# Reordered engine programs in the GNN and FFN loops, with a bank reassignment and a gelu residue moved between engines

A Trainium2 kernel in raw Bass, reviewed for correctness before it was run.

## The reference

~~~python
import numpy as np
import jax
import jax.numpy as jnp
def _softmax(x, axis=-1):
    return jax.nn.softmax(x, axis=axis)
def _gelu(x):
    return jax.nn.gelu(x, approximate=True)
def _silu(x):
    return jax.nn.silu(x)
def _sigmoid(x):
    return jax.nn.sigmoid(x)
def _layernorm(x, axis=-1, eps=1e-05):
    m = jnp.mean(x, axis=axis, keepdims=True)
    v = jnp.var(x, axis=axis, keepdims=True)
    return (x - m) / jnp.sqrt(v + eps)
def _scatter_add(tgt, idx, src, axis=0):
    return tgt.at[idx].add(src)
def _segment_sum(src, seg, n):
    return jax.ops.segment_sum(src, seg, n)
kernel_name = 'mk_adj_ffn_d1_adj_r2_748388'
def setup_inputs(seed: int=0):
    np.random.seed(seed)
    _w = jnp.asarray
    def _rec_inputs():
        import jax
        import jax.numpy as jnp
        _gk = jax.random.key(seed)
        x = -0.0001538 + 1 * jax.random.normal(jax.random.fold_in(_gk, 1), (128, 128, 384), jnp.float32)
        _a = jax.random.bernoulli(jax.random.fold_in(_gk, 2), 0.03125, (128, 128, 128))
        _af = _a.astype(jnp.float32)
        adj = _af
        return (x, adj)
    x, adj = _rec_inputs()
    def _L0_gnn_setup():
        import jax, jax.numpy as jnp
        import numpy as np
        LN_EPS = 1e-12
        def _digcn_forward(hidden_state, adjacency_matrix, Wl, bl, Ws, bs, Wr, br, ln_w, ln_b):
            B, S, D = hidden_state.shape
            temper = jnp.asarray(D, jnp.float32) ** 0.5
            i = jnp.arange(S)
            upper = (i[None, :] > i[:, None]).astype(hidden_state.dtype)
            lower = (i[None, :] < i[:, None]).astype(hidden_state.dtype)
            def layer(h, params):
                wl, b_l, ws, b_s, wr, b_r, g, beta = params
                u = jnp.einsum('bid,bjd->bij', h, h) / temper
                a = jax.nn.softmax(u, axis=-1)
                delta = a * adjacency_matrix
                attn = delta / (jnp.sum(delta, axis=-1, keepdims=True) + 1e-10)
                hl = h @ wl.T + b_l
                hs = h @ ws.T + b_s
                hr = h @ wr.T + b_r
                diag_a = jnp.diagonal(attn, axis1=1, axis2=2)
                ctx = jnp.einsum('bij,bjd->bid', attn * upper, hl) + diag_a[..., None] * hs + jnp.einsum('bij,bjd->bid', attn * lower, hr)
                mean = ctx.mean(-1, keepdims=True)
                var = ctx.var(-1, keepdims=True)
                o = (ctx - mean) / jnp.sqrt(var + LN_EPS) * g + beta
                return (jax.nn.relu(o), None)
            out, _ = jax.lax.scan(layer, hidden_state, (Wl, bl, Ws, bs, Wr, br, ln_w, ln_b))
            return out
        key = jax.random.key(seed)
        ks = jax.random.split(key, 6)
        B, S, D, L = (8, 512, 384, 2)
        scale = (1.0 / D) ** 0.5
        hidden_state = jax.random.normal(ks[0], (B, S, D), jnp.float32)
        adjacency_matrix = (jax.random.uniform(ks[1], (B, S, S)) < 0.05).astype(jnp.float32)
        Wl = jax.random.normal(ks[2], (L, D, D), jnp.float32) * scale
        Ws = jax.random.normal(ks[3], (L, D, D), jnp.float32) * scale
        Wr = jax.random.normal(ks[4], (L, D, D), jnp.float32) * scale
        bl = jnp.zeros((L, D), jnp.float32)
        bs = jnp.zeros((L, D), jnp.float32)
        br = jnp.zeros((L, D), jnp.float32)
        ln_w = jnp.ones((L, D), jnp.float32)
        ln_b = jnp.zeros((L, D), jnp.float32)
        return dict(hidden_state=hidden_state, adjacency_matrix=adjacency_matrix, Wl=Wl, bl=bl, Ws=Ws, bs=bs, Wr=Wr, br=br, ln_w=ln_w, ln_b=ln_b)
    _L0_gnn_all = _L0_gnn_setup()
    _L0_gnn_in = {k: v for k, v in _L0_gnn_all.items() if k in ('Wl', 'bl', 'Ws', 'bs', 'Wr', 'br', 'ln_w', 'ln_b')}
    del _L0_gnn_all
    def _L0_ffn_setup():
        import jax, jax.numpy as jnp
        import numpy as np
        H = 384
        R = 64
        E = 8
        B, S = (8, 1024)
        key = jax.random.key(seed)
        ks = jax.random.split(key, 10)
        s_in = 1.0 / np.sqrt(H)
        s_r = 1.0 / np.sqrt(R)
        return {'x': jax.random.normal(ks[0], (B, S, H), dtype=jnp.float32), 'enc_w': jax.random.uniform(ks[1], (H, R), jnp.float32, -s_in, s_in), 'enc_b': jax.random.uniform(ks[2], (R,), jnp.float32, -s_in, s_in), 'sw_w': jax.random.uniform(ks[3], (R, E), jnp.float32, -s_r, s_r), 'sw_b': jax.random.uniform(ks[4], (E,), jnp.float32, -s_r, s_r), 'w1': jax.random.uniform(ks[5], (E, H, R), jnp.float32, -s_in, s_in), 'b1': jax.random.uniform(ks[6], (E, R), jnp.float32, -s_in, s_in), 'w2': jax.random.uniform(ks[7], (E, R, H), jnp.float32, -s_r, s_r), 'b2': jax.random.uniform(ks[8], (E, H), jnp.float32, -s_r, s_r)}
    _L0_ffn_all = _L0_ffn_setup()
    _L0_ffn_in = {k: v for k, v in _L0_ffn_all.items() if k in ('enc_w', 'enc_b', 'sw_w', 'sw_b', 'w1', 'b1', 'w2', 'b2')}
    del _L0_ffn_all
    return {'x': x, 'adj': adj, 'L0_gnn_Wl': _L0_gnn_in['Wl'], 'L0_gnn_bl': _L0_gnn_in['bl'], 'L0_gnn_Ws': _L0_gnn_in['Ws'], 'L0_gnn_bs': _L0_gnn_in['bs'], 'L0_gnn_Wr': _L0_gnn_in['Wr'], 'L0_gnn_br': _L0_gnn_in['br'], 'L0_gnn_ln_w': _L0_gnn_in['ln_w'], 'L0_gnn_ln_b': _L0_gnn_in['ln_b'], 'L0_ffn_enc_w': _L0_ffn_in['enc_w'], 'L0_ffn_enc_b': _L0_ffn_in['enc_b'], 'L0_ffn_sw_w': _L0_ffn_in['sw_w'], 'L0_ffn_sw_b': _L0_ffn_in['sw_b'], 'L0_ffn_w1': _L0_ffn_in['w1'], 'L0_ffn_b1': _L0_ffn_in['b1'], 'L0_ffn_w2': _L0_ffn_in['w2'], 'L0_ffn_b2': _L0_ffn_in['b2']}
def reference(x, adj, L0_gnn_Wl, L0_gnn_bl, L0_gnn_Ws, L0_gnn_bs, L0_gnn_Wr, L0_gnn_br, L0_gnn_ln_w, L0_gnn_ln_b, L0_ffn_enc_w, L0_ffn_enc_b, L0_ffn_sw_w, L0_ffn_sw_b, L0_ffn_w1, L0_ffn_b1, L0_ffn_w2, L0_ffn_b2):
    import jax
    import jax.numpy as jnp
    def _L0_gnn_ref(hidden_state, adjacency_matrix, Wl, bl, Ws, bs, Wr, br, ln_w, ln_b):
        import jax, jax.numpy as jnp
        import numpy as np
        LN_EPS = 1e-12
        def _digcn_forward(hidden_state, adjacency_matrix, Wl, bl, Ws, bs, Wr, br, ln_w, ln_b):
            B, S, D = hidden_state.shape
            temper = jnp.asarray(D, jnp.float32) ** 0.5
            i = jnp.arange(S)
            upper = (i[None, :] > i[:, None]).astype(hidden_state.dtype)
            lower = (i[None, :] < i[:, None]).astype(hidden_state.dtype)
            def layer(h, params):
                wl, b_l, ws, b_s, wr, b_r, g, beta = params
                u = jnp.einsum('bid,bjd->bij', h, h) / temper
                a = jax.nn.softmax(u, axis=-1)
                delta = a * adjacency_matrix
                attn = delta / (jnp.sum(delta, axis=-1, keepdims=True) + 1e-10)
                hl = h @ wl.T + b_l
                hs = h @ ws.T + b_s
                hr = h @ wr.T + b_r
                diag_a = jnp.diagonal(attn, axis1=1, axis2=2)
                ctx = jnp.einsum('bij,bjd->bid', attn * upper, hl) + diag_a[..., None] * hs + jnp.einsum('bij,bjd->bid', attn * lower, hr)
                mean = ctx.mean(-1, keepdims=True)
                var = ctx.var(-1, keepdims=True)
                o = (ctx - mean) / jnp.sqrt(var + LN_EPS) * g + beta
                return (jax.nn.relu(o), None)
            out, _ = jax.lax.scan(layer, hidden_state, (Wl, bl, Ws, bs, Wr, br, ln_w, ln_b))
            return out
        return _digcn_forward(hidden_state, adjacency_matrix, Wl, bl, Ws, bs, Wr, br, ln_w, ln_b)
    def _L0_ffn_ref(x, enc_w, enc_b, sw_w, sw_b, w1, b1, w2, b2):
        import jax, jax.numpy as jnp
        import numpy as np
        H = 384
        R = 64
        E = 8
        B, S = (8, 1024)
        b, s, d = x.shape
        xt = x.reshape(-1, d)
        x_enc = xt @ enc_w + enc_b
        route_prob = jax.nn.softmax(x_enc @ sw_w + sw_b, axis=-1)
        route_prob_max = jnp.max(route_prob, axis=-1)
        routes = jnp.argmax(route_prob, axis=-1)
        onehot = jax.nn.one_hot(routes, E, dtype=xt.dtype)
        h = jnp.einsum('td,edr->ter', xt, w1) + b1[None]
        h = jax.nn.gelu(h, approximate=False)
        h = h * onehot[..., None]
        out = jnp.einsum('ter,erd->td', h, w2) + onehot @ b2
        out = out * route_prob_max[:, None]
        return out.reshape(b, s, d)
    x = x + _L0_gnn_ref(_layernorm(x, axis=-1), adj, L0_gnn_Wl, L0_gnn_bl, L0_gnn_Ws, L0_gnn_bs, L0_gnn_Wr, L0_gnn_br, L0_gnn_ln_w, L0_gnn_ln_b)
    x = x + _L0_ffn_ref(_layernorm(x, axis=-1), L0_ffn_enc_w, L0_ffn_enc_b, L0_ffn_sw_w, L0_ffn_sw_b, L0_ffn_w1, L0_ffn_b1, L0_ffn_w2, L0_ffn_b2)
    return x
_drawn_inputs = setup_inputs
def setup_inputs(seed=0):
    import zlib
    import numpy as np
    out = dict(_drawn_inputs(seed))
    spreads = {'L0_gnn_bl': (0.0, 0.1),
     'L0_gnn_bs': (0.0, 0.415),
     'L0_gnn_br': (0.0, 0.1),
     'L0_gnn_ln_w': (1.0, 0.2),
     'L0_gnn_ln_b': (0.0, 0.1)}
    factors = {'L0_ffn_enc_b': 8.0, 'L0_ffn_sw_b': 3.521, 'L0_ffn_b1': 31.552, 'L0_ffn_b2': 5.045}
    for name, (base, spread) in spreads.items():
        noise = np.random.default_rng([zlib.crc32(name.encode()), seed]).standard_normal(out[name].shape)
        drawn = base * np.exp(spread * noise) if base else spread * noise
        out[name] = jnp.asarray(drawn.astype(out[name].dtype))
    for name, factor in factors.items():
        out[name] = (out[name] * factor).astype(out[name].dtype)
    return out
~~~

## The kernel before

This version passed the check below.

Parts that the change does not touch are left out, as marked.

~~~python
from contextlib import ExitStack
import numpy as np
import concourse.bass as bass
from concourse import mybir
F32 = mybir.dt.float32
F32R = mybir.dt.float32r
ALU = mybir.AluOpType
ACT = mybir.ActivationFunctionType
AX_X = mybir.AxisListType.X
P = 128
LN_INPUT_EPS = 1e-5
LN_LAYER_EPS = 1e-12
DENOM_EPS = 1e-10
SWITCHED_OFF = float(2 ** 40)
SPLIT = 32
def build(nc, x, adj, Wl, bl, Ws, bs, Wr, br, ln_w, ln_b,
          enc_w, enc_b, sw_w, sw_b, w1, b1, w2, b2, out):
    B, S, D = x.shape
    L = Wl.shape[0]
    C = D // P
    E, _, R = w1.shape
    Q = E * R // P
    G = 4
    NG = B // G
    TOK = G * P
    assert S == P and D == C * P and L == 2 and E * R == Q * P and TOK == 512 and NG % 4 == 0 and B >= 8
    ctx = ExitStack()
    with ctx:
        def sb(name, shape, dt=F32, where=ctx):
            return where.enter_context(nc.sbuf_tensor(name, shape, dt))
        def sem(name):
            return ctx.enter_context(nc.semaphore(name))
        def per_layer(name):
            return [sem(f"{name}{l}") for l in range(L)]
        x1_dram = nc.dram_tensor("x1_scratch", [B, S, D], F32, kind="Internal").ap()
        bank = [ctx.enter_context(nc.psum_tensor(f"bank{k}", [P, 512], F32)) for k in range(8)]
# ... lines 37 to 51 left out
        BK = 2 * SPLIT + 3
# ... lines 53 to 57 left out
        with setup_ctx:
# ... lines 59 to 80 left out
            FFN_LOADS, CONST_LOADS = C + 1, 18
            with nc.Block() as block:
# ... lines 83 to 144 left out
                def _(act):
                    n = 0
                    for l in range(L):
                        for m in range(3):
                            for dc in range(C):
                                act.wait_ge(wT_done, n + 1)
                                act.copy(wT_hi[:, l, m, dc, :], bank[n % 2][:, 0:D]).then_inc(wT_hi_made, 1)
                                n += 1
                    act.wait_ge(ffn_in, 16 * FFN_LOADS)
# ... lines 154 to 159 left out
                def _(dve):
# ... lines 161 to 174 left out
                    for l in range(L):
                        for m in range(3):
                            for dc in range(C):
                                dve.wait_ge(wT_hi_made, n + 1)
                                dve.tensor_tensor(wT_lo[:, l, m, dc, :], bank[n % 2][:, 0:D],
                                                  wT_hi[:, l, m, dc, :].bitcast(F32),
                                                  ALU.subtract).then_inc(wT_lo_made, 1)
                                n += 1
                    dve.wait_ge(split_hi, 2)
# ... lines 184 to 208 left out
        with gnn_ctx:
# ... lines 210 to 253 left out
            ln1_bn_done, ln1_stats_done = sem("ln1_bn_done"), sem("ln1_stats_done")
            ln1_eps_added, ln1_rstd_done, ln1_scale_ready = sem("ln1_eps_added"), sem("ln1_rstd_done"), sem("ln1_scale_ready")
            h_ready, masks_ready = per_layer("h_ready"), per_layer("masks_ready")
            hT_done, hT_ready, hThi_ready, hTlo_ready = (per_layer(n) for n in (
# ... lines 258 to 264 left out
            deltaT_done, deltaThi_ready, deltaTlo_ready, sumsT_done, sumsT_ready = (per_layer(n) for n in (
                "deltaT_done", "deltaThi_ready", "deltaTlo_ready", "sumsT_done", "sumsT_ready"))
            agg_done, agghi_ready, agglo_ready = (per_layer(n) for n in ("agg_done", "agghi_ready", "agglo_ready"))
            self_done, self_ready, ctx_done, ctx_ready = (per_layer(n) for n in (
                "self_done", "self_ready", "ctx_done", "ctx_ready"))
            bn_done, stats_done, scaled_once, eps_added, rstd_done, scale_ready = (per_layer(n) for n in (
                "bn_done", "stats_done", "scaled_once", "eps_added", "rstd_done", "scale_ready"))
            centred, tail_done = per_layer("centred"), per_layer("tail_done")
            relu_done, x1_ready = sem("relu_done"), sem("x1_ready")
            hT_bank, score_bank, deltaT_bank, self_bank, ctx_bank = bank[0], bank[1], bank[2], bank[3], bank[4]
            agg_bank = bank[5:8]
            def unit(s, l):
                return None if isinstance(s, int) and not 0 <= s < B else (s, l)
            def half_steps(i):
                return ((unit(i, 0), unit(i - 2, 1), unit(i - 1, 0), unit(i - 1, 1)),
                        (unit(i - 1, 1), unit(i, 0), unit(i - 2, 1), unit(i + 1, 0)))
            def before(s, l):
                if l == 0:
                    return unit(s - 2, 1) or unit(s - 1, 0)
                return unit(s + 1, 0) or unit(s - 1, 1)
            FIRST, LAST = 3, B - 2
            def steps(eng, step):
# ... lines 287 to 292 left out
            with nc.Block() as block:
                @block.sync
                def _(sp):
# ... lines 296 to 307 left out
                    def step(i):
                        if unit(i + 1, 0):
                            load_x(i + 1)
                            load_adj(i + 1, 0)
                        if unit(i, 0):
                            load_adj(i, 1)
                        if unit(i - 2, 1):
                            sp.wait_ge(x1_ready, i - 1)
                            sp.dma_start(x1_dram[i - 2, :, :], x1_out[:]).then_inc(x1_stored, 16)
                        if unit(i - 1, 1):
                            load_residual(i - 1)
                    load_x(0)
# ... lines 320 to 323 left out
                def _(pe):
# ... lines 325 to 369 left out
                    def neighbour_sums(s, l):
# ... lines 371 to 374 left out
                        for c in range(C):
                            if before(s, l):
                                sb_, lb = before(s, l)
                                pe.wait_ge(agglo_ready[lb], C * sb_ + c + 1)
                            o = agg_bank[c][:, 0:2 * P]
                            hi, lo = h_hi[l][:, c * P:(c + 1) * P], h_lo[l][:, c * P:(c + 1) * P]
                            pe.matmul(o, hi, deltaT_hi[:], start=True, stop=False)
                            pe.matmul(o, hi, deltaT_lo[:], start=False, stop=False)
                            pe.matmul(o, lo, deltaT_hi[:], start=False, stop=True).then_inc(agg_done[l], 1)
                    def projection(s, l, chunks):
                        if 0 in chunks and before(s, l):
                            sb_, lb = before(s, l)
                            pe.wait_ge(ctx_ready[lb], sb_ + 1)
                        for c in chunks:
                            pe.wait_ge(agghi_ready[l], C * s + c + 1)
                            pe.wait_ge(agglo_ready[l], C * s + c + 1)
                            for side in range(2):
                                hi = agg_hi[:, c, side * P:(side + 1) * P]
                                lo = agg_lo[:, c, side * P:(side + 1) * P]
                                w_hi, w_lo = wT_hi[:, l, 2 * side, c, :], wT_lo[:, l, 2 * side, c, :]
                                pe.matmul(ctx_bank[:, 0:D], hi, w_hi, start=(c == 0 and side == 0), stop=False)
                                pe.matmul(ctx_bank[:, 0:D], hi, w_lo, start=False, stop=False)
                                pe.matmul(ctx_bank[:, 0:D], lo, w_hi, start=False, stop=False)
# ... lines 398 to 401 left out
                    def step(i):
                        for front, back, _, turned in half_steps(i):
                            if back:
                                projection(*back, range(0, 1))
                            if front:
                                scores(*front)
                            if back:
                                projection(*back, range(1, C))
                            if front:
                                turn_delta(*front)
                            if back:
                                biases(*back)
                            if front:
                                self_product(*front, range(0, 1))
# ... lines 416 to 425 left out
                def _(act):
# ... lines 427 to 441 left out
                    def relu(s, l):
                        act.wait_ge(tail_done[l], s + 1)
                        if l == 0:
# ... lines 445 to 448 left out
                            act.activation(h[1][:], normed[0][:], ACT.Relu).then_inc(h_ready[1], 1)
                        else:
                            if not isinstance(s, int) or s > 0:
                                act.wait_ge(x1_ready, s)
                            act.activation(relu_out[:], normed[1][:], ACT.Relu).then_inc(relu_done, 1)
                    def normalise_x(s):
# ... lines 455 to 459 left out
                        act.activation(h[0][:], x_in[:], ACT.Identity, bias=ln1_shift[:, 0:1],
                                       scale=ln1_scale[:, 0:1]).then_inc(h_ready[0], 1)
                    def exponentials(s, l):
                        act.wait_ge(negmax_ready[l], s + 1)
                        if before(s, l):
# ... lines 465 to 480 left out
                    def copy_agg(s, l):
# ... lines 482 to 484 left out
                        for c in range(C):
                            act.wait_ge(agg_done[l], C * s + c + 1)
                            act.copy(agg_hi[:, c, :], agg_bank[c][:, 0:2 * P]).then_inc(agghi_ready[l], 1)
                    def step(i):
                        for half, (front, back, tail, _) in enumerate(half_steps(i)):
                            if front:
                                copy_hT(*front)
                            if back:
                                self_weighting(*back)
                            if tail:
                                relu(*tail)
                            if half == 1 and unit(i + 1, 0):
                                normalise_x(i + 1)
                            if front:
                                exponentials(*front)
                                copy_deltaT(*front)
                                copy_sums(*front)
                                copy_agg(*front)
                    normalise_x(0)
                    steps(act, step)
                @block.vector
                def _(dve):
                    def x_stats(s):
                        dve.wait_ge(x_loaded, 16 * (s + 1))
                        dve.bn_stats(ln1_bn[:], x_in[:]).then_inc(ln1_bn_done, 1)
                        dve.wait_ge(ln1_bn_done, s + 1)
                        if not isinstance(s, int) or s > 0:
                            dve.wait_ge(ln1_scale_ready, s)
                        dve.nop(nofuse=True)
                        dve.bn_aggr(ln1_mv[:], ln1_bn[:]).then_inc(ln1_stats_done, 1)
                    def split_h(s, l):
                        dve.wait_ge(h_ready[l], s + 1)
                        if not isinstance(s, int) or s > 0:
                            dve.wait_ge(agg_done[l], C * s)
                            dve.wait_ge(hlo_ready[l], s)
                        dve.tensor_copy(h_hi[l][:], h[l][:]).then_inc(hhi_ready[l], 1)
                    def row_maximum(s, l):
                        dve.wait_ge(scores_done[l], s + 1)
                        dve.tensor_reduce(row_max[l][:], score_bank[:, 0:P], AX_X, ALU.max).then_inc(max_done[l], 1)
# ... lines 524 to 537 left out
                    def pack_sums(s, l):
# ... lines 539 to 547 left out
                        dve.tensor_tensor(pack[l][:, 2 * SPLIT:BK], sums[l][:], pack[l][:, 0:3].bitcast(F32),
                                          ALU.subtract).then_inc(sums_ready[l], 1)
                    def denominator(s, l):
                        dve.wait_ge(sum_done[l], s + 1)
                        dve.scalar_tensor_tensor(denom[l][:], exp_sum[l][:], DENOM_EPS, sum_all[l][:],
                                                 ALU.mult, ALU.add).then_inc(denom_done[l], 1)
                    def inverse(s, l):
# ... lines 555 to 557 left out
                        dve.reciprocal(inv_denom[l][:], denom[l][:]).then_inc(inv_done[l], 1)
                    def add_self(s, l):
                        dve.wait_ge(ctx_done[l], s + 1)
                        dve.wait_ge(self_ready[l], s + 1)
# ... lines 562 to 570 left out
                    def centre(s, l):
                        dve.wait_ge(stats_done[l], s + 1)
                        if not isinstance(s, int) or s > 0:
                            dve.wait_ge(h_ready[1] if l == 0 else relu_done, s)
                        dve.scalar_tensor_tensor(normed[l][:], ctx_sb[l][:], mv[l][:, 0:1], gamma[:, l, :],
                                                 ALU.subtract, ALU.mult).then_inc(centred[l], 1)
                    def scale_shift(s, l):
                        dve.wait_ge(scale_ready[l], s + 1)
                        dve.wait_ge(centred[l], s + 1)
                        dve.scalar_tensor_tensor(normed[l][:], normed[l][:], out_scale[l][:, 0:1], beta[:, l, :],
                                                 ALU.mult, ALU.add).then_inc(tail_done[l], 1)
                    def deltaT_low(s, l):
                        dve.wait_ge(deltaThi_ready[l], s + 1)
                        dve.tensor_tensor(deltaT_lo[:], deltaT_bank[:, 0:2 * P], deltaT_hi[:].bitcast(F32),
                                          ALU.subtract).then_inc(deltaTlo_ready[l], 1)
                    def agg_low(s, l):
                        for c in range(C):
                            dve.wait_ge(agghi_ready[l], C * s + c + 1)
                            dve.tensor_tensor(agg_lo[:, c, :], agg_bank[c][:, 0:2 * P],
                                              agg_hi[:, c, :].bitcast(F32), ALU.subtract
                                              ).then_inc(agglo_ready[l], 1)
                    def step(i):
                        for half, (front, back, tail, _) in enumerate(half_steps(i)):
                            if front:
                                split_h(*front)
                            if tail:
                                scale_shift(*tail)
                            if front:
                                row_maximum(*front)
                            if front:
                                masked_sums(*front)
                                pack_sums(*front)
                                denominator(*front)
                            if back:
                                add_self(*back)
                            if front:
                                inverse(*front)
                                deltaT_low(*front)
                            if back:
                                ctx_stats(*back)
                            if half == 0 and unit(i + 1, 0):
                                x_stats(i + 1)
                            if back:
                                ctx_moments(*back)
                            if front:
                                agg_low(*front)
                            if back:
                                centre(*back)
                    x_stats(0)
                    steps(dve, step)
                @block.gpsimd
                def _(pool):
                    def split_hT(s, l):
                        pool.wait_ge(hThi_ready[l], s + 1)
                        pool.tensor_tensor(hT_lo[l][:], hT[l][:], hT_hi[l][:].bitcast(F32), ALU.subtract
                                           ).then_inc(hTlo_ready[l], 1)
                    def split_h(s, l):
                        pool.wait_ge(hhi_ready[l], s + 1)
                        pool.tensor_tensor(h_lo[l][:], h[l][:], h_hi[l][:].bitcast(F32), ALU.subtract
                                           ).then_inc(hlo_ready[l], 1)
                    def residual(s):
# ... lines 632 to 680 left out
                    def step(i):
                        for half, (front, back, tail, turned) in enumerate(half_steps(i)):
                            if front:
                                split_hT(*front)
                                split_h(*front)
                            if tail and tail[1] == 1:
                                residual(tail[0])
                            if turned:
                                make_masks(*turned)
                            if back:
                                layer_scale(*back)
                            if half == 0 and unit(i + 1, 0):
                                x_scale(i + 1)
                    x_scale(0)
# ... lines 695 to 698 left out
        with ffn_ctx:
            def pair(name, shape, dt=F32):
                return [sb(f"{name}{k}", shape, dt, ffn_ctx) for k in range(2)]
            ROUTE = SPLIT + E
            RING = 4
# ... lines 704 to 709 left out
            n2T_lo = pair("n2T_lo", [P, C, TOK], F32R)
            gelu_out = sb("gelu_out", [P, Q, TOK], F32, ffn_ctx)
            gelu_hi = sb("gelu_hi", [P, Q, TOK], F32R, ffn_ctx)
            gelu_lo = sb("gelu_lo", [P, Q, TOK], F32R, ffn_ctx)
            bn2 = sb("bn2", [P, G, 6], F32, ffn_ctx)
            mv2 = sb("mv2", [P, G, 2], F32, ffn_ctx)
# ... lines 716 to 734 left out
            names = ("bn2_done mv2_done var2_done scale2_done shift2a_done shift2_done n2_act_ready n2_dve_ready "
                     "consts_made rank_base one_hot_zeroed logitsT_done logitsT_ready parts_done parts_ready raw_done "
                     "logits_done top_done below_done odds_ready odds_sum_done prob_ready is_top_done "
                     "key_done best_done one_hot_ready oneT_done oneT_ready").split()
            (bn2_done, mv2_done, var2_done, scale2_done, shift2a_done, shift2_done, n2_act_ready,
             n2_dve_ready,
             consts_made, rank_base, one_hot_zeroed, logitsT_done, logitsT_ready, parts_done, parts_ready, raw_done,
             logits_done, top_done, below_done, odds_ready, odds_sum_done, prob_ready, is_top_done,
             key_done, best_done, one_hot_ready, oneT_done, oneT_ready) = map(sem, names)
            x1_loaded = [sem(f"x1_loaded_{r}") for r in range(RING)]
            out_stored = [sem(f"out_stored_{k}") for k in range(2)]
            n2T_done, n2Thi_ready, n2Tlo_ready = map(sem, ("n2T_done", "n2Thi_ready", "n2Tlo_ready"))
            hidden_done, gelu_ready, geluhi_ready, gelulo_ready = map(sem, (
                "hidden_done", "gelu_ready", "geluhi_ready", "gelulo_ready"))
            y_done, y_ready = map(sem, ("y_done", "y_ready"))
            n2T_bank = (bank[0], bank[1], bank[0])
            logitsT_bank, small_bank = bank[2], bank[3]
            hidden_bank = (bank[4], bank[5])
            y_bank = (bank[6], bank[7])
            x1_groups = x1_dram.rearrange("(g t) p d -> g p t d", t=G)
            out_groups = out.rearrange("(g t) p d -> g p t d", t=G)
            def there(g):
                return not isinstance(g, int) or g < NG
            def groups(eng, group):
                for g in range(RING):
# ... lines 760 to 765 left out
            with nc.Block() as block:
# ... lines 767 to 779 left out
                    groups(sp, group)
                    for k in range(2):
                        sp.wait_ge(out_stored[k], 8 * NG)
                @block.tensor
                def _(pe):
                    def turn_tokens(g, c):
                        if c == 0:
                            pe.wait_ge(n2_act_ready, g + 1)
                            pe.wait_ge(n2_dve_ready, g + 1)
                        if c == 2:
                            pe.wait_ge(n2Tlo_ready, C * g + 1)
                        elif not isinstance(g, int) or g > 0:
                            pe.wait_ge(n2Tlo_ready, C * g if c == 0 else C * (g - 1) + 2)
                        for t in range(G):
                            last = pe.transpose(n2T_bank[c][:, t * P:(t + 1) * P],
                                                n2[:, t, c * P:(c + 1) * P], ident[:])
                        last.then_inc(n2T_done, 1)
                    def route(g, j):
                        if not isinstance(g, int) or g > 0:
                            pe.wait_ge(oneT_ready, g)
                        for c in range(C):
                            pe.wait_ge(n2Thi_ready, C * g + c + 1)
                            pe.matmul(logitsT_bank[:, :], route_w[:, c, :], n2T_hi[j][:, c, :],
                                      start=(c == 0), stop=False)
                        for c in range(C):
                            pe.wait_ge(n2Tlo_ready, C * g + c + 1)
                            last = pe.matmul(logitsT_bank[:, :], route_w[:, c, :], n2T_lo[j][:, c, :],
                                             start=False, stop=(c == C - 1))
                        last.then_inc(logitsT_done, 1)
                    def turn_logits(g):
                        pe.wait_ge(logitsT_ready, g + 1)
                        if not isinstance(g, int) or g > 0:
                            pe.wait_ge(parts_ready, g)
                        pe.nop(nofuse=True)
                        for t in range(G):
# ... lines 815 to 824 left out
                    def hidden(g, j, q):
                        if q >= 2:
                            pe.wait_ge(gelu_ready, Q * g + q - 1)
                        elif not isinstance(g, int) or g > 0:
                            pe.wait_ge(gelu_ready, Q * (g - 1) + q + 3)
                        o = hidden_bank[q % 2][:, :]
                        for c in range(C):
# ... lines 832 to 836 left out
                        pe.matmul(o, switch_off[:, q, :], oneT[j][:], start=False, stop=True
                                  ).then_inc(hidden_done, 1)
                    def output(g, k, t):
                        if t >= 2:
                            pe.wait_ge(y_ready, G * g + t - 1)
                        elif not isinstance(g, int) or g > 0:
                            pe.wait_ge(y_ready, G * (g - 1) + t + 3)
                        o = y_bank[t % 2][:, 0:D]
                        tok = slice(t * P, (t + 1) * P)
                        for q in range(Q):
                            if t == 0:
                                pe.wait_ge(geluhi_ready, Q * g + q + 1)
                                pe.wait_ge(gelulo_ready, Q * g + q + 1)
                            pe.matmul(o, gelu_hi[:, q, tok], w2_hi[:, q, :], start=(q == 0), stop=False)
                            pe.matmul(o, gelu_hi[:, q, tok], w2_lo[:, q, :], start=False, stop=False)
                            pe.matmul(o, gelu_lo[:, q, tok], w2_hi[:, q, :], start=False, stop=False)
                        pe.matmul(o, oneT[k][:, tok], b2_rows[:], start=False, stop=True).then_inc(y_done, 1)
                    def group(g, r):
                        j, following = r % 2, there(g + 1)
                        for q in range(Q - 1):
                            hidden(g, j, q)
                        if following:
                            turn_tokens(g + 1, 0)
                            turn_tokens(g + 1, 1)
                        hidden(g, j, Q - 1)
                        if following:
                            turn_tokens(g + 1, 2)
                            route(g + 1, 1 - j)
                        output(g, j, 0)
                        if following:
                            turn_logits(g + 1)
                        output(g, j, 1)
                        output(g, j, 2)
                        if following:
                            turn_one_hot(g + 1)
                        output(g, j, 3)
                    for c in range(C):
                        turn_tokens(0, c)
                    route(0, 0)
                    turn_logits(0)
# ... lines 877 to 879 left out
                def _(act):
                    def normalise(g, r):
# ... lines 882 to 887 left out
                        last.then_inc(n2_act_ready, 1)
                    def copy_tokensT(g, j, c):
                        act.wait_ge(n2T_done, C * g + c + 1)
                        if not isinstance(g, int) or g > 1:
                            act.wait_ge(hidden_done, Q * (g - 1))
                        act.copy(n2T_hi[j][:, c, :], n2T_bank[c][:, :]).then_inc(n2Thi_ready, 1)
                    def copy_logitsT(g):
                        act.wait_ge(logitsT_done, g + 1)
                        act.copy(logitsT[:], logitsT_bank[0:ROUTE, :]).then_inc(logitsT_ready, 1)
                    def copy_one_hotT(g, k):
                        act.wait_ge(oneT_done, g + 1)
                        if not isinstance(g, int) or g > 1:
                            act.wait_ge(y_done, G * (g - 1))
                        act.copy(oneT[k][:], logitsT_bank[0:ROUTE, :]).then_inc(oneT_ready, 1)
                    def gelu(g, q):
                        act.wait_ge(hidden_done, Q * g + q + 1)
                        if not isinstance(g, int) or g > 0:
                            act.wait_ge(gelulo_ready, Q * (g - 1) + q + 1)
                        act.activation(gelu_out[:, q, :], hidden_bank[q % 2][:, :], ACT.Gelu,
                                       bias=b1_col[:, q:q + 1]).then_inc(gelu_ready, 1)
                    def group(g, r):
                        j, following = r % 2, there(g + 1)
                        gelu(g, 0)
                        if following:
                            normalise(g + 1, (r + 1) % RING)
                        gelu(g, 1)
                        gelu(g, 2)
                        if following:
                            copy_tokensT(g + 1, 1 - j, 0)
                            copy_tokensT(g + 1, 1 - j, 1)
                        gelu(g, 3)
                        if following:
                            copy_tokensT(g + 1, 1 - j, 2)
                            copy_logitsT(g + 1)
                            copy_one_hotT(g + 1, 1 - j)
                    assert Q == 4 and C == 3
                    normalise(0, 0)
                    for c in range(C):
                        copy_tokensT(0, 0, c)
                    copy_logitsT(0)
                    copy_one_hotT(0, 0)
                    groups(act, group)
                @block.vector
                def _(dve):
# ... lines 932 to 943 left out
                    def gelu_high(g, q):
                        dve.wait_ge(gelu_ready, Q * g + q + 1)
                        if not isinstance(g, int) or g > 0:
                            dve.wait_ge(y_done, G * g)
                        dve.tensor_copy(gelu_hi[:, q, :], gelu_out[:, q, :]).then_inc(geluhi_ready, 1)
                    def normalise(g, r):
                        dve.wait_ge(shift2_done, g + 1)
                        if not isinstance(g, int) or g > 0:
                            dve.wait_ge(n2T_done, C * g)
                        for t in range(G // 2):
                            last = dve.tensor_scalar(n2[:, t, :], x1[r][:, t, :], scale2[:, t:t + 1],
                                                     shift2[:, t:t + 1], ALU.mult, ALU.add)
                        last.then_inc(n2_dve_ready, 1)
                    def tokensT_low(g, j, c):
                        dve.wait_ge(n2Thi_ready, C * g + c + 1)
                        dve.tensor_tensor(n2T_lo[j][:, c, :], n2T_bank[c][:, :], n2T_hi[j][:, c, :].bitcast(F32),
                                          ALU.subtract).then_inc(n2Tlo_ready, 1)
                    def route_first(g):
                        dve.wait_ge(parts_done, g + 1)
                        dve.tensor_copy(parts[:], small_bank[:, 0:G * ROUTE].rearrange("p (t r) -> p t r", t=G)
                                        ).then_inc(parts_ready, 1)
                        dve.wait_ge(parts_ready, g + 1)
                        dve.tensor_tensor(raw[:], parts[:, :, 0:E], parts[:, :, SPLIT:ROUTE], ALU.add
                                          ).then_inc(raw_done, 1)
# ... lines 968 to 975 left out
                        dve.tensor_tensor(below_top[:], logits[:], top[:].unsqueeze(2).broadcast_to([P, G, E]),
                                          ALU.subtract).then_inc(below_done, 1)
                        dve.tensor_tensor(is_top[:], logits[:], top[:].unsqueeze(2).broadcast_to([P, G, E]),
                                          ALU.is_equal).then_inc(is_top_done, 1)
                    def route_second(g):
# ... lines 981 to 991 left out
                        last.then_inc(one_hot_ready, 1)
                    def probability(g, k):
                        dve.wait_ge(odds_ready, g + 1)
                        dve.tensor_reduce(odds_sum[:], odds[:], AX_X, ALU.add).then_inc(odds_sum_done, 1)
# ... lines 996 to 1006 left out
                    def group(g, r):
                        j, following = r % 2, there(g + 1)
                        if following:
                            stats(g + 1, (r + 1) % RING)
                        gelu_high(g, 0)
                        if following:
                            normalise(g + 1, (r + 1) % RING)
                        gelu_high(g, 1)
                        gelu_high(g, 2)
                        if following:
                            tokensT_low(g + 1, 1 - j, 0)
                            tokensT_low(g + 1, 1 - j, 1)
                        gelu_high(g, 3)
                        if following:
                            tokensT_low(g + 1, 1 - j, 2)
                        combine(g, r, 0)
                        if following:
                            route_first(g + 1)
                            route_second(g + 1)
                        combine(g, r, 1)
                        combine(g, r, 2)
                        if following:
                            probability(g + 1, 1 - j)
                        combine(g, r, 3)
                    dve.memset(one_hot[:].bitcast(F32), 0.0)
                    stats(0, 0)
                    normalise(0, 0)
                    for c in range(C):
                        tokensT_low(0, 0, c)
                    route_first(0)
                    route_second(0)
                    probability(0, 0)
                    groups(dve, group)
                @block.gpsimd
                def _(pool):
                    def token_scale(g):
                        pool.wait_ge(mv2_done, g + 1)
                        if not isinstance(g, int) or g > 0:
                            pool.wait_ge(n2_act_ready, g)
                            pool.wait_ge(n2_dve_ready, g)
                        pool.nop(nofuse=True)
# ... lines 1048 to 1054 left out
                        pool.tensor_scalar(shift2[:], shift2a[:], -1.0, None, ALU.mult).then_inc(shift2_done, 1)
                    def gelu_low(g, q):
                        pool.wait_ge(geluhi_ready, Q * g + q + 1)
                        pool.tensor_tensor(gelu_lo[:, q, :], gelu_out[:, q, :], gelu_hi[:, q, :].bitcast(F32),
                                           ALU.subtract).then_inc(gelulo_ready, 1)
                    def exponentials(g):
                        pool.wait_ge(below_done, g + 1)
                        if not isinstance(g, int) or g > 0:
                            pool.wait_ge(odds_sum_done, g)
                        pool.tensor_tensor(odds[:], euler[:], below_top[:], ALU.pow).then_inc(odds_ready, 1)
                    def group(g, r):
                        if there(g + 1):
                            token_scale(g + 1)
                        for q in range(Q):
                            gelu_low(g, q)
                        if there(g + 1):
                            exponentials(g + 1)
                    pool.memset(euler[:], float(np.e))
                    for e in range(E):
                        last = pool.memset(rank[:, :, e:e + 1], float(E - e))
                    last.then_inc(consts_made, 1)
                    token_scale(0)
                    exponentials(0)
                    groups(pool, group)
_INS = ["x", "adj", "L0_gnn_Wl", "L0_gnn_bl", "L0_gnn_Ws", "L0_gnn_bs", "L0_gnn_Wr", "L0_gnn_br",
        "L0_gnn_ln_w", "L0_gnn_ln_b", "L0_ffn_enc_w", "L0_ffn_enc_b", "L0_ffn_sw_w", "L0_ffn_sw_b",
        "L0_ffn_w1", "L0_ffn_b1", "L0_ffn_w2", "L0_ffn_b2"]
_OUTS = [((128, 128, 384), "float32")]
def kernel(**inputs):
# ... lines 1084 to 1089 left out
    for name in _INS:
        a = _np.ascontiguousarray(inputs[name])
        arrays[f"in_{name}_dram"] = a
        args.append(nc.dram_tensor(f"in_{name}_dram", a.shape, _mybir.dt.from_np(a.dtype), kind="ExternalInput").ap())
    for i, (shape, dtype) in enumerate(_OUTS):
        dt = _mybir.dt.from_np(_np.dtype(dtype))
        args.append(nc.dram_tensor(f"out_{i}_dram", shape, dt, kind="ExternalOutput").ap())
# ... lines 1097 to 1101 left out
~~~

## The change

The change shortens the critical path of both pipelined loops. In the GNN loop the score maximum, exponentials and delta residue of the front unit run ahead of the finishing work of older units, and the input statistics and aggregate residues are split so that other work fits between them. In the FFN loop the third transposed token chunk gets its own PSUM turn in `bank[3]`, so all three chunks are turned together before the last hidden block. The fourth gelu residue moves from GpSimd to VectorE under its own semaphore, and the probability is computed in the group that uses it.

~~~diff
--- before.py
+++ after.py
@@ -490,14 +490,15 @@
                             if front:
                                 copy_hT(*front)
                             if back:
                                 self_weighting(*back)
+                            if front:
+                                exponentials(*front)
                             if tail:
                                 relu(*tail)
                             if half == 1 and unit(i + 1, 0):
                                 normalise_x(i + 1)
                             if front:
-                                exponentials(*front)
                                 copy_deltaT(*front)
                                 copy_sums(*front)
                                 copy_agg(*front)
                     normalise_x(0)
@@ -506,8 +507,9 @@
                 def _(dve):
                     def x_stats(s):
                         dve.wait_ge(x_loaded, 16 * (s + 1))
                         dve.bn_stats(ln1_bn[:], x_in[:]).then_inc(ln1_bn_done, 1)
+                    def x_moments(s):
                         dve.wait_ge(ln1_bn_done, s + 1)
                         if not isinstance(s, int) or s > 0:
                             dve.wait_ge(ln1_scale_ready, s)
                         dve.nop(nofuse=True)
@@ -582,42 +584,45 @@
                     def deltaT_low(s, l):
                         dve.wait_ge(deltaThi_ready[l], s + 1)
                         dve.tensor_tensor(deltaT_lo[:], deltaT_bank[:, 0:2 * P], deltaT_hi[:].bitcast(F32),
                                           ALU.subtract).then_inc(deltaTlo_ready[l], 1)
-                    def agg_low(s, l):
-                        for c in range(C):
-                            dve.wait_ge(agghi_ready[l], C * s + c + 1)
-                            dve.tensor_tensor(agg_lo[:, c, :], agg_bank[c][:, 0:2 * P],
-                                              agg_hi[:, c, :].bitcast(F32), ALU.subtract
-                                              ).then_inc(agglo_ready[l], 1)
+                    def agg_low(s, l, c):
+                        dve.wait_ge(agghi_ready[l], C * s + c + 1)
+                        dve.tensor_tensor(agg_lo[:, c, :], agg_bank[c][:, 0:2 * P],
+                                          agg_hi[:, c, :].bitcast(F32), ALU.subtract
+                                          ).then_inc(agglo_ready[l], 1)
                     def step(i):
                         for half, (front, back, tail, _) in enumerate(half_steps(i)):
                             if front:
                                 split_h(*front)
+                                row_maximum(*front)
                             if tail:
                                 scale_shift(*tail)
-                            if front:
-                                row_maximum(*front)
                             if front:
                                 masked_sums(*front)
                                 pack_sums(*front)
                                 denominator(*front)
-                            if back:
-                                add_self(*back)
-                            if front:
                                 inverse(*front)
                                 deltaT_low(*front)
                             if back:
+                                add_self(*back)
                                 ctx_stats(*back)
                             if half == 0 and unit(i + 1, 0):
                                 x_stats(i + 1)
+                            if front:
+                                agg_low(*front, 0)
+                            if half == 0 and unit(i + 1, 0):
+                                x_moments(i + 1)
                             if back:
                                 ctx_moments(*back)
                             if front:
-                                agg_low(*front)
+                                agg_low(*front, 1)
+                                agg_low(*front, 2)
                             if back:
                                 centre(*back)
+                    assert C == 3
                     x_stats(0)
+                    x_moments(0)
                     steps(dve, step)
                 @block.gpsimd
                 def _(pool):
                     def split_hT(s, l):
@@ -743,12 +748,12 @@
              key_done, best_done, one_hot_ready, oneT_done, oneT_ready) = map(sem, names)
             x1_loaded = [sem(f"x1_loaded_{r}") for r in range(RING)]
             out_stored = [sem(f"out_stored_{k}") for k in range(2)]
             n2T_done, n2Thi_ready, n2Tlo_ready = map(sem, ("n2T_done", "n2Thi_ready", "n2Tlo_ready"))
-            hidden_done, gelu_ready, geluhi_ready, gelulo_ready = map(sem, (
-                "hidden_done", "gelu_ready", "geluhi_ready", "gelulo_ready"))
+            hidden_done, gelu_ready, geluhi_ready = map(sem, ("hidden_done", "gelu_ready", "geluhi_ready"))
+            gelulo_ready, gelulast_ready = map(sem, ("gelulo_ready", "gelulast_ready"))
             y_done, y_ready = map(sem, ("y_done", "y_ready"))
-            n2T_bank = (bank[0], bank[1], bank[0])
+            n2T_bank = (bank[0], bank[1], bank[3])
             logitsT_bank, small_bank = bank[2], bank[3]
             hidden_bank = (bank[4], bank[5])
             y_bank = (bank[6], bank[7])
             x1_groups = x1_dram.rearrange("(g t) p d -> g p t d", t=G)
@@ -785,12 +790,13 @@
                     def turn_tokens(g, c):
                         if c == 0:
                             pe.wait_ge(n2_act_ready, g + 1)
                             pe.wait_ge(n2_dve_ready, g + 1)
-                        if c == 2:
-                            pe.wait_ge(n2Tlo_ready, C * g + 1)
-                        elif not isinstance(g, int) or g > 0:
-                            pe.wait_ge(n2Tlo_ready, C * g if c == 0 else C * (g - 1) + 2)
+                        if not isinstance(g, int) or g > 0:
+                            if c < 2:
+                                pe.wait_ge(n2Tlo_ready, C * (g - 1) + c + 1)
+                            else:
+                                pe.wait_ge(parts_ready, g)
                         for t in range(G):
                             last = pe.transpose(n2T_bank[c][:, t * P:(t + 1) * P],
                                                 n2[:, t, c * P:(c + 1) * P], ident[:])
                         last.then_inc(n2T_done, 1)
@@ -844,10 +850,12 @@
                         o = y_bank[t % 2][:, 0:D]
                         tok = slice(t * P, (t + 1) * P)
                         for q in range(Q):
                             if t == 0:
-                                pe.wait_ge(geluhi_ready, Q * g + q + 1)
-                                pe.wait_ge(gelulo_ready, Q * g + q + 1)
+                                if q < Q - 1:
+                                    pe.wait_ge(gelulo_ready, (Q - 1) * g + q + 1)
+                                else:
+                                    pe.wait_ge(gelulast_ready, g + 1)
                             pe.matmul(o, gelu_hi[:, q, tok], w2_hi[:, q, :], start=(q == 0), stop=False)
                             pe.matmul(o, gelu_hi[:, q, tok], w2_lo[:, q, :], start=False, stop=False)
                             pe.matmul(o, gelu_lo[:, q, tok], w2_hi[:, q, :], start=False, stop=False)
                         pe.matmul(o, oneT[k][:, tok], b2_rows[:], start=False, stop=True).then_inc(y_done, 1)
@@ -855,13 +863,12 @@
                         j, following = r % 2, there(g + 1)
                         for q in range(Q - 1):
                             hidden(g, j, q)
                         if following:
-                            turn_tokens(g + 1, 0)
-                            turn_tokens(g + 1, 1)
+                            for c in range(C):
+                                turn_tokens(g + 1, c)
                         hidden(g, j, Q - 1)
                         if following:
-                            turn_tokens(g + 1, 2)
                             route(g + 1, 1 - j)
                         output(g, j, 0)
                         if following:
                             turn_logits(g + 1)
@@ -901,9 +908,12 @@
                         act.copy(oneT[k][:], logitsT_bank[0:ROUTE, :]).then_inc(oneT_ready, 1)
                     def gelu(g, q):
                         act.wait_ge(hidden_done, Q * g + q + 1)
                         if not isinstance(g, int) or g > 0:
-                            act.wait_ge(gelulo_ready, Q * (g - 1) + q + 1)
+                            if q < Q - 1:
+                                act.wait_ge(gelulo_ready, (Q - 1) * (g - 1) + q + 1)
+                            else:
+                                act.wait_ge(gelulast_ready, g)
                         act.activation(gelu_out[:, q, :], hidden_bank[q % 2][:, :], ACT.Gelu,
                                        bias=b1_col[:, q:q + 1]).then_inc(gelu_ready, 1)
                     def group(g, r):
                         j, following = r % 2, there(g + 1)
@@ -912,13 +922,12 @@
                             normalise(g + 1, (r + 1) % RING)
                         gelu(g, 1)
                         gelu(g, 2)
                         if following:
-                            copy_tokensT(g + 1, 1 - j, 0)
-                            copy_tokensT(g + 1, 1 - j, 1)
+                            for c in range(C):
+                                copy_tokensT(g + 1, 1 - j, c)
                         gelu(g, 3)
                         if following:
-                            copy_tokensT(g + 1, 1 - j, 2)
                             copy_logitsT(g + 1)
                             copy_one_hotT(g + 1, 1 - j)
                     assert Q == 4 and C == 3
                     normalise(0, 0)
@@ -953,8 +962,12 @@
                         for t in range(G // 2):
                             last = dve.tensor_scalar(n2[:, t, :], x1[r][:, t, :], scale2[:, t:t + 1],
                                                      shift2[:, t:t + 1], ALU.mult, ALU.add)
                         last.then_inc(n2_dve_ready, 1)
+                    def gelu_low(g, q):
+                        dve.wait_ge(geluhi_ready, Q * g + q + 1)
+                        dve.tensor_tensor(gelu_lo[:, q, :], gelu_out[:, q, :], gelu_hi[:, q, :].bitcast(F32),
+                                          ALU.subtract).then_inc(gelulast_ready, 1)
                     def tokensT_low(g, j, c):
                         dve.wait_ge(n2Thi_ready, C * g + c + 1)
                         dve.tensor_tensor(n2T_lo[j][:, c, :], n2T_bank[c][:, :], n2T_hi[j][:, c, :].bitcast(F32),
                                           ALU.subtract).then_inc(n2Tlo_ready, 1)
@@ -1013,30 +1026,27 @@
                             normalise(g + 1, (r + 1) % RING)
                         gelu_high(g, 1)
                         gelu_high(g, 2)
                         if following:
-                            tokensT_low(g + 1, 1 - j, 0)
-                            tokensT_low(g + 1, 1 - j, 1)
+                            for c in range(C):
+                                tokensT_low(g + 1, 1 - j, c)
+                        probability(g, j)
                         gelu_high(g, 3)
-                        if following:
-                            tokensT_low(g + 1, 1 - j, 2)
+                        gelu_low(g, 3)
                         combine(g, r, 0)
                         if following:
                             route_first(g + 1)
                             route_second(g + 1)
                         combine(g, r, 1)
                         combine(g, r, 2)
-                        if following:
-                            probability(g + 1, 1 - j)
                         combine(g, r, 3)
                     dve.memset(one_hot[:].bitcast(F32), 0.0)
                     stats(0, 0)
                     normalise(0, 0)
                     for c in range(C):
                         tokensT_low(0, 0, c)
                     route_first(0)
                     route_second(0)
-                    probability(0, 0)
                     groups(dve, group)
                 @block.gpsimd
                 def _(pool):
                     def token_scale(g):
@@ -1064,9 +1074,9 @@
                         pool.tensor_tensor(odds[:], euler[:], below_top[:], ALU.pow).then_inc(odds_ready, 1)
                     def group(g, r):
                         if there(g + 1):
                             token_scale(g + 1)
-                        for q in range(Q):
+                        for q in range(Q - 1):
                             gelu_low(g, q)
                         if there(g + 1):
                             exponentials(g + 1)
                     pool.memset(euler[:], float(np.e))
~~~

## The check

The check is the build for the chip, then a run in the instruction-level simulator with its race detector on. The run must end, and the outputs must be finite and agree with the reference within bounds. The ways it can end:

A. it passes
B. a data race: two accesses to the same memory (SBUF, PSUM or DRAM) that nothing orders, a PSUM bank conflict among them
C. a semaphore race: a wait that different increments can meet, or an increment or clear that is not ordered with a wait and can change what the wait sees
D. deadlock or hang: instructions wait on each other for ever, whether the build finds the cycle, the simulator stops, or the run times out
E. NaN or inf turns up in an output or on the way
F. wrong values: finite, but they differ from the reference by more than the check allows
G. a read of memory that was never written or still holds another tile's data, or an access out of bounds
H. the build refuses the kernel: no space, an operand or instruction that the hardware rules do not allow, or a check of the builder such as low-precision accumulation
I. the chip stops the program with an error

## The review, before the run

**`bank[3]`, now shared by chunk 2 and `small_bank`.** This is the riskiest edit.
- Group g+1's chunk 2 is written after `pe.wait_ge(parts_ready, g)`, which for argument g+1 means g+1 increments. `route_first(0..g)` gives exactly g+1, so the parts of group g have been read.
- In the other direction, `turn_logits(g+1)` follows `route(g+1)` on PE. `route` waited for `n2Tlo_ready` at 3(g+1)+3, and that subtract itself waited for ScalarE's copy. Both readers of chunk 2 have finished.
- All 160 columns that VectorE reads are rewritten by `turn_logits`. Group 0 needs no wait because the GNN block has ended.

**Banks 0 and 1.** Each now holds one chunk. The wait `C * (g - 1) + c + 1` is the previous group's residue of that same chunk. VectorE issues residues in order 0, 1, 2, so the count is exact.

**Gelu residue counts.**
- GpSimd increments `gelulo_ready` three times per group. PE waits for 3g+q+1 and ScalarE for 3(g-1)+q+1, both correct.
- `gelulast_ready` rises once per group. PE waits for g+1 and ScalarE for g.
- Dropping PE's `geluhi_ready` wait is safe. Each residue waits for `geluhi_ready` before it runs, including VectorE's own self-wait at 4g+4.
- `gelu_lo[:, 3, :]` is rewritten only after `gelu_high` has waited for `y_done` at 4g.

**Probability.**
- `probability(g, j)` uses the same parity buffer as before and runs once per group, the last group included.
- GpSimd's `exponentials(g+1)` needs `odds_sum_done` at g+1, which VectorE reaches before `route_first(g+1)`.
- `below_top` is rewritten only after VectorE has waited for `odds_ready` at g+1. There is no cycle and no overwrite.

**FFN progress.** `turn_tokens(g+1, 2)`, ScalarE's chunk 2 copy and its residue all precede hidden block 3 on their engines. None of them needs `gelu(g, 3)`. `output(g, 0)` needs `gelulast_ready`, which VectorE raises before `combine(g, r, 0)`.

**GNN progress.** Take half-step n with front u_n, back u_{n-1} and tail u_{n-2}.
- `row_maximum(front)` needs scores, whose visible predecessors come from half n-1 or from the start of half n. `scale_shift(tail)` may follow it.
- `exponentials` needs nothing from `relu` or `normalise_x`. The turn of the next h comes later on PE.
- `deltaT_low(front)` needs `turn_delta`, which PE issues before `biases(back)`, so it may precede `add_self(back)`.
- `agg_low(front, 0)` before `ctx_moments(back)` delays `layer_scale`. GpSimd has already issued the front's splits by then, so nothing feeds back.
- `x_moments(i+1)` stays in half 0, and its consumer `normalise_x` is in half 1.

**GNN buffers.**
- `deltaT_lo` is safe because `agg_low(back, 2)` in the previous half followed the last matmul that read it.
- `agg_lo` is still written after `add_self(back)`, which waits for `ctx_done`.
- `inv_denom[l]` was last used by u_{n-2}, and `scale_shift(tail)` has waited for its `scale_ready`.
- On VectorE a same-engine read after a write needs a wait or an explicit drain: the Trainium skill's page "VectorE: DVE Perf Modes" states that the DRAIN after every op does not make it safe. The new neighbours `denominator`/`inverse` and `add_self`/`ctx_stats` were already adjacent in the old edge trips where back or front was `None`, and that version passed.

**Numerics and build.** The arithmetic is the same fp32 subtract into float32r. VectorE already does this for `agg_lo`. No memory is added and there is one more semaphore. `x_moments(0)` is in the prologue.

**Least trusted place.** It is the lost order "`add_self(back)` before `deltaT_low(front)`". `deltaTlo_ready` used to imply that the self term had been consumed, so a later `self_weighting` could have leaned on that chain if its buffer is single. The hidden lines cannot settle this. However, `projection` carries an explicit `ctx_ready` wait that the same chain would have made redundant, so the code does not appear to lean on it.

Chances: A 0.88, B 0.05, C 0.01, D 0.03, E 0.005, F 0.01, G 0.005, H 0.005, I 0.005.

Forecast: A.

## The result

The version passed the check.

## Which parts matter

Each of these was run through the same check:

- the change without its part at lines 789 to 863 (from `if c == 2:`) of the kernel before: deadlocked ("DeadlockException: Deadlock detected! / simulate(): machine quiescent with 14 timeline(s) still parked — deadlock: /   core 0 I-2316: parked on SemWait { wait: SyncWait { sync_type: semaphore, id: 252, ant_name: Some("y_ready"), wait_mode: sem_ge_imm, wait_value: Some(4), wait_reg: None }, receive_overhead_ns: 0 }")

## Why

The full change passed. One run leaves out the TensorE edits at lines 789 to 863: the `turn_tokens` waits, the `output` waits and the new order in `group`. It deadlocked.

**Gelu residue counts.** GpSimd now runs `for q in range(Q - 1):`, so `gelulo_ready` rises three times per group. The fourth residue runs on VectorE and raises `gelulast_ready` once. The passing version changes both waiters to match. TensorE waits for `(Q - 1) * g + q + 1` or `g + 1`, and ScalarE for `(Q - 1) * (g - 1) + q + 1` or `g`.

Without the TensorE part, `output(0, 0, 0)` still waits at q=3 for `Q * g + q + 1`, which is 4. The code orders are these.
- GpSimd, group 0: `gelu_low` for q=0, 1 and 2 gives 3. Then comes `exponentials(1)`, and only after it group 1's first `gelu_low`, the fourth increment.
- `exponentials(1)` waits for `below_done` at 2. VectorE raises that in `route_first(1)`, which stands after `combine(0, r, 0)`.
- The body of `combine` is left out above. By its place it needs `y_done` from `output(0, 0, 0)`. `route_first(1)` also waits for `parts_done` at 2, and `turn_logits(1)` stands after `output(0, 0, 0)` on TensorE.

TensorE therefore waits for GpSimd, GpSimd for VectorE, and VectorE for TensorE.

The printed waiter is parked on `y_ready` at 4. TensorE's own wait for 4 is in `output(1, j, 1)`, which it has not reached. A store of group 0's output, waiting for four combined tiles, would fit, but those lines are left out. The message does not name the engine.

**`bank[3]`.** `pe.wait_ge(parts_ready, g)` in `turn_tokens(g, 2)` asks that the parts of group g-1 have been copied out. The chunk 0 wait on `n2_dve_ready` already implies this. VectorE normalises group g only after `route_first(g - 1)`, which itself waits for `parts_ready`.

A threshold one higher would hang (not run). The holder, `route_first(g)`, needs `turn_logits(g)`, which stands later on TensorE than the waiter.

In the other direction, `turn_logits(g)` follows `route(g)`. `route` waits for `n2Tlo_ready` at `C * g + c + 1` up to c=2, and that residue waited for `n2Thi_ready`. Both readers of chunk 2 are done. `turn_logits(g)` cannot run ahead of `route(g)`: its wait for `logitsT_ready` at g+1 follows `logitsT_done`, which `route(g)` raises.

**Probability.** `probability(g, j)` runs once per group, before `route_first(g + 1)` on VectorE. GpSimd's `exponentials(g + 1)` waits for `odds_sum_done` at g+1, so `odds` is not overwritten early. Its own wait for `odds_ready` at g+1 also stands before `route_first(g + 1)` rewrites `below_top`.

**GNN loop.** In each half-step, front and back belong to different layers, and tail has the front's layer. The buffers indexed by `[l]` therefore do not meet between `inverse(*front)` and `add_self(*back)`.

`deltaT_lo` is single. Its readers in the printed lines are the neighbour-sum matmuls, the back unit's among them. `agg_low` for that unit, in the half-step before, waited for `agghi_ready`, which follows `agg_done` of all three chunks.

`exponentials(*front)` still stands after `copy_hT(*front)`, which feeds the scores. `x_stats` and `x_moments` are still paired in half 0 and in the prologue.

**Not settled.** The failing run removes three TensorE edits at once and, by the trace above, stops in group 0. It fits the count mismatch, and does not test the `parts_ready` wait or the new token order alone. No run isolates the GNN reordering. Whether the hidden `self_weighting` lines once relied on the old order is answered only by the pass as a whole.

## On a chip

A simulator pass does not show that the new order is faster on a chip. The Trainium skill's page "SBUF — State Buffer" says that a VectorE instruction with two SBUF inputs and a GpSimd instruction that reads SBUF contend, the second to start being blocked until the first finishes, and the `gelu_low` moved to VectorE is such an instruction beside GpSimd's remaining residues. No chip run is shown.

## The review in hindsight

The review was right. The step that decided it was "GpSimd increments `gelulo_ready` three times per group. PE waits for 3g+q+1 and ScalarE for 3(g-1)+q+1, both correct." The run without the TensorE edits deadlocked, as the old threshold of 4 against three increments predicts.

The review ranked `bank[3]` as the riskiest edit. It missed that the chunk 0 wait on `n2_dve_ready` already orders the parts copy, so that place was safer than it was ranked. The place named as least trusted, `deltaT_low(front)` ahead of `add_self(back)`, held in the run. The review said fairly that the hidden lines left its reason open.

## What to carry to other kernels

When a change alters how many times a semaphore rises per loop trip, recompute the threshold of every waiter on every engine. Here, in the run without the TensorE edits, three increments against an old wait for a fourth closed a cycle through two other engines within the first group. When work moves to another engine, give it its own semaphore and check what stands in front of the next increment on each engine. The wait that a deadlock report prints may be only a bystander, so trace back to the wait whose count can no longer be met.
